# A change to a kernel

A Trainium2 kernel in raw Bass. Each change is traced through the code before it is run; then its result is given, and at the end why.

## The inputs

From the reference program:

~~~python
kernel_name = 'mk_lm_tower_d1_tok_ids1024_r4_47531c'
~~~

The reference program's inputs, by name, type and shape:

~~~text
x: int32 [32, 128]
L0_tok_weight: float32 [50257, 256]
L0_attn_q_proj: float32 [256, 256]
L0_attn_k_proj: float32 [256, 256]
L0_attn_v_proj: float32 [256, 256]
L0_attn_o_proj: float32 [256, 256]
L0_ffn_wg: float32 [256, 8]
L0_ffn_W1: float32 [8, 256, 1024]
L0_ffn_b1: float32 [8, 1024]
L0_ffn_W2: float32 [8, 1024, 256]
L0_ffn_b2: float32 [8, 256]
~~~

## The kernel

This version passes the check below. Parts that the changes do not touch are left out, as marked.

~~~python
from contextlib import ExitStack
import concourse.bass as bass
from concourse import mybir
P = 128
F32 = mybir.dt.float32
F32R = mybir.dt.float32r
BF16 = mybir.dt.bfloat16
U32 = mybir.dt.uint32
I32 = mybir.dt.int32
ALU = mybir.AluOpType
ACT = mybir.ActivationFunctionType
AX_X = mybir.AxisListType.X
EPS = 1e-5
Q_MASK = tuple(2.0 ** e for e in (116, 90, 64, 38, 12))
# ... lines 15 to 21 stand in the diff
        self.n, self.off, self.period = n, off, period
        self.slot = off % period
    def times(self, per, more=0):
        base = per * self.off + more
        return base if isinstance(self.n, int) else self.n * (per * self.period) + base
# ... lines 27 to 29 left out
    def back(self, k):
        return Turn(self.n, self.off - k, self.period)
def wait(engine, semaphore, value):
    if isinstance(value, int) and value <= 0:
        return
    engine.wait_ge(semaphore, value)
def hold(engine, semaphore, value):
    wait(engine, semaphore, value)
    if not isinstance(value, int):
        engine.nop(nofuse=True)
def lm_block(nc, x, table, wq, wk, wv, wo, wg, W1, b1, W2, b2, out):
    NB, S = x.shape
    D = table.shape[1]
    E, _, F = W1.shape
    H, DK = 16, D // 16
    N = NB * S
    CAP = int(N / E * 1.25) + 1
    KC = D // P
    GB = 2
    NG = NB // GB
    GT = GB * S
    QUADS = H // 4
    PARTS = 3
    KS_ROWS = 6 * DK
    SCALE = float(DK) ** -0.5
    NT = 6
    TS = -(-CAP // NT)
    TS += TS % 2
    SL = NT * TS
    NH = SL // 2
    FC = F // P
    NOWHERE = 1 << 20
    assert S == P and TS <= P and NH <= 512 and KC * F == FC * D
    slots = nc.dram_tensor("rows_of_slots", [E * SL, ROW], F32)
# ... lines 64 to 66 left out
    with ExitStack() as whole:
        def sb_in(scope):
            return lambda name, shape, dt: scope.enter_context(nc.sbuf_tensor(name, shape, dt))
        sb = sb_in(whole)
        def sem(name):
            return whole.enter_context(nc.semaphore(name))
        bank = {n: whole.enter_context(nc.psum_tensor(n, [P, 512], F32))
                for n in ("S0", "S1", "C0", "C1", "PV", "M0", "M1", "M2")}
        bS = [bank["S0"], bank["S1"]]
        bC = [bank["C0"], bank["C1"]]
        bPV, bM0, bM1, bM2 = bank["PV"], bank["M0"], bank["M1"], bank["M2"]
# ... lines 78 to 81 left out
        halfneg = sb("halfneg", [P, 8], F32)
# ... lines 83 to 116 left out
def attention_phase(nc, sb_in, sem, v):
    x, table, wq, wk, wv, wo, wg, b1, b2 = (v[n] for n in ("x", "table", "wq", "wk", "wv", "wo", "wg", "b1", "b2"))
    NB, S, D, E, H, DK, CAP, KC, GB, NG, GT, QUADS = (
        v[n] for n in ("NB", "S", "D", "E", "H", "DK", "CAP", "KC", "GB", "NG", "GT", "QUADS"))
    PARTS, KS_ROWS, SCALE, SL, FC, NOWHERE, N = (
        v[n] for n in ("PARTS", "KS_ROWS", "SCALE", "SL", "FC", "NOWHERE", "N"))
    slots, qparts, kparts, outf = (v[n] for n in ("slots", "qparts", "kparts", "outf"))
    bS, bC, bPV, bM0, bM1, bM2 = (v[n] for n in ("bS", "bC", "bPV", "bM0", "bM1", "bM2"))
    identf, biases, halfneg, raw, load_half = (
# ... lines 126 to 129 left out
    MASKS = 8
    Q_PAIRS = ((0, 0), (1, 2), (0, 1))
    K_PAIRS = ((1, 2), (0, 0), (0, 1))
    with ExitStack() as scope:
        sb = sb_in(scope)
        h = sb("h", [P, NB, ROW], F32)
        pos = [sb(f"pos{i}", [P, GB], U32) for i in range(2)]
        trib, constb = v["trib"], v["constb"]
# ... lines 138 to 157 stand in the diff
        rs1 = sb("rs1", [P, GB], F32)
        xn = sb("xn", [P, GB, D], F32)
        xth = sb("xth", [P, KC, GT], F32R)
        xtl = sb("xtl", [P, KC, GT], F32R)
# ... lines 162 to 167 left out
        va = [sb(f"va{i}", [P, GB, H, 2 * DK], F32) for i in range(RING)]
        mx = [sb(f"mx{i}", [P, H, GB], F32) for i in range(RING)]
        nm = [sb(f"nm{i}", [GB * H, S], BF16) for i in range(RING)]
        pt = [sb(f"pt{i}", [P, 4, S], F32) for i in range(4)]
        osb = [sb(f"os{i}", [P, QUADS, S], F32) for i in range(GB)]
        rec = sb("rec", [P, GB, H], F32)
        on = sb("on", [P, GB, D], F32)
        oth = sb("oth", [P, KC, GT], F32R)
# ... lines 176 to 185 stand in the diff
        oh = sb("oh", [P, GB, E], BF16)
        dl = sb("dl", [P, GB, E], F32)
        ex = sb("ex", [P, GB, E], F32)
        se = sb("se", [P, GB], F32)
# ... lines 190 to 193 left out
        d_x, d_w, d_c, d_init, v_ones = (sem(n) for n in ("d_x", "d_w", "d_c", "d_init", "v_ones"))
        d_g = [sem(f"d_g{i}") for i in range(RING)]
        d_qw, d_kw = sem("d_qw"), sem("d_kw")
        d_q = [sem(f"d_q{i}") for i in range(RING)]
        d_k = [sem(f"d_k{i}") for i in range(RING)]
        d_sh = [sem(f"d_sh{i}") for i in range(RING)]
        d_rows, d_slot, v_pos = v["d_rows"], v["d_slot"], v["v_pos"]
        g_set, g_cst, v_cst = sem("g_set"), sem("g_cst"), sem("v_cst")
        p_qmask, p_kmask, a_mask = sem("p_qmask"), sem("p_kmask"), sem("a_mask")
# ... lines 203 to 220 stand in the diff
            return Turn(n, off, RING)
        LAST = NG + AHEAD
# ... lines 223 to 242 stand in the diff
        def sync(sp):
            sp.dma_start(xi[:, :], x).then_inc(d_x, 16)
            for m, w in enumerate((wq, wk, wv, wo)):
                sp.dma_start(wraw[:, m], w.rearrange("(c p) d -> p c d", p=P)).then_inc(d_w, 16)
            sp.dma_start(wgs[:, :, :], wg.rearrange("(k p) e -> p k e", p=P)).then_inc(d_c, 16)
            sp.dma_start(bias_raw[0:E * FC, :], b1.rearrange("e (c p) -> (e c) p", p=P)).then_inc(d_c, 16)
            sp.dma_start(bias_raw[E * FC:, :], b2.rearrange("e (c p) -> (e c) p", p=P)).then_inc(d_c, 16)
            def stacks(parts, stacked, pairs, done):
                for r, (first, second) in enumerate(pairs):
# ... lines 252 to 254 left out
                    sp.dma_start(stacked[r:KS_ROWS:3, :, :], rows_of).then_inc(done, 16)
            def fixed_rows(i):
                for stack, rows_of, more in ((ks[i], kmask8, 1), (qs[i], qmask8, 2)):
                    sp.wait_ge(a_mask, more)
                    sp.dma_start(stack[KS_ROWS:, :, :].rearrange("p h t -> p (h t)").rearrange(
                                     "p (a c) -> p a c", c=MASKS * S),
                                 rows_of.unsqueeze(1).to_broadcast([P - KS_ROWS, H * GT // S // MASKS, MASKS * S])
                                 ).then_inc(d_fixed[i], 16)
            fixed_rows(0)
            fixed_rows(1)
            def step(n, i):
                g = group(n, i)
                if g:
                    hold(sp, pe_C, g.back(RING - 1).times(UNITS))
                    if g.off >= RING:
                        sp.dma_start(qs[g.slot][KS_ROWS:KS_ROWS + 1, :, :], qmask[0:H * GT // P, :]).then_inc(d_zero[g.slot], 16)
# ... lines 271 to 287 left out
                        sp.dma_start(slots[:, :].rearrange("(p a m) c -> p a (m c)", p=96, a=BLANKS)[:, c], blank
                                     ).then_inc(d_init, 16)
                if i == BLANKS + 1:
                    sp.wait_ge(d_init, 16 * BLANKS)
# ... lines 292 to 298 stand in the diff
                                 h[:, bass.ds(g.times(GB), GB), 0:D]).then_inc(d_rows, 16)
            steps(sp, step)
        def gpsimd(pool):
            pool.memset(identf[:, :], 0.0).then_inc(g_cst, 1)
# ... lines 303 to 307 left out
            pool.affine_select(out=trib[:, :], in_=trib[:, :], compare_op=ALU.is_ge, fill=0.0, base=0,
                               pattern=[[1, P]], channel_multiplier=-1).then_inc(g_set, 1)
            pool.iota(eps_of[:, :], pattern=[[0, GB], [1, E]], base=0, channel_multiplier=0).then_inc(g_set, 1)
            pool.iota(h[:, :, D + 3].bitcast(U32), pattern=[[P, NB]], base=0, channel_multiplier=1).then_inc(g_set, 1)
# ... lines 312 to 324 stand in the diff
                    pool.indirect_dma_start(out=h[:, b, 0:D], out_offset=None, in_=table,
                                            in_offset=bass.IndirectOffsetOnAxis(ap=idt[:, b:b + 1], axis=0)
                                            ).then_inc(d_g[g % RING], 16)
            def mask_rows():
                per, at = len(Q_MASK), KS_ROWS + 1
# ... lines 330 to 337 left out
                pool.affine_select(out=kmask[:, :], in_=kmask[:, :], compare_op=ALU.is_ge, fill=1.0, base=-at,
                                   pattern=[[0, S]], channel_multiplier=1).then_inc(p_kmask, 1)
# ... lines 340 to 347 left out
                                   ).then_inc(p_qmask, 1)
            gathers = list(range(NG))
            pool.wait_ge(v_idt, 1)
            for g in gathers[:2]:
# ... lines 352 to 359 stand in the diff
            del gathers[:1]
            def step(n, i):
                for s in range(UNITS):
                    g, u = shift_unit(n, i, s, C_LAG)
                    if g:
                        buf = pt[u % 4]
                        hold(pool, a_exp, g.times(UNITS, u + 1))
                        pool.affine_select(out=buf[:, :, :], in_=buf[:, :, :], compare_op=ALU.is_ge, fill=0.0,
                                           base=0, pattern=[[0, 4], [1, S]], channel_multiplier=-1
                                           ).then_inc(p_sel, 1)
                    g = group(n, i)
                    if g and s == 2:
                        wait(pool, a_q2, g.times(1, 1))
                        pool.tensor_tensor(qp[:, 2], qr[:, :, :], qp[:, 1], ALU.subtract).then_inc(p_q3, 1)
                    if g and s == 3:
                        wait(pool, a_k2, g.times(1, 1))
# ... lines 376 to 398 stand in the diff
            steps(pool, step)
        def scalar(act):
            for m in range(4):
                act.wait_ge(pe_w, m + 1)
# ... lines 403 to 408 stand in the diff
                    act.activation(dst.rearrange("p (a t) -> p a t", t=S),
                                   src[KS_ROWS:, :].unsqueeze(1).to_broadcast([P - KS_ROWS, MASKS, S]), ACT.Copy
                                   ).then_inc(a_mask, 1)
            def step(n, i):
                def scores(s):
                    g, u = shift_unit(n, i, s, C_LAG)
                    if g:
                        wait(act, pe_C, g.times(UNITS, u + 1))
                        wait(act, pe_PV, g.times(UNITS, u - 3))
                        act.activation(pt[u % 4][:, :, :], bC[u % 2][:, :].rearrange("p (j t) -> p j t", j=4),
                                       ACT.Exp, scale=SCALE).then_inc(a_exp, 1)
                def values(g, b):
                    if g:
                        wait(act, pe_PV, g.times(UNITS, 4 * b + 4))
                        act.activation(osb[b][:, :, :], bPV[:, :].rearrange("p (a t) -> p a t", a=QUADS),
                                       ACT.Copy).then_inc(a_os, 1)
# ... lines 425 to 429 left out
                def second_part(g, rest_done, parts, rest, second_done):
                    wait(act, rest_done, g.times(1, 1))
                    act.activation(parts[:, 1], rest[:, :, :], ACT.Copy).then_inc(second_done, 1)
                def from_bank(dst, src, done, g, signal):
# ... lines 434 to 462 stand in the diff
                scores(2)
                if g0:
                    second_part(g0, v_qr, qp, qr, a_q2)
                if g0:
# ... lines 467 to 473 left out
                if g2:
                    wait(act, pe_mT, g2.times(1, 1))
                    act.activation(nm[g2.slot][:, :], bM2[0:GB * H, 0:S], ACT.Copy, scale=-1.0).then_inc(a_nm, 1)
                    hold(act, a_nm, g2.times(1, 1))
                    hold(act, pe_C, g2.back(RING - 1).times(UNITS))
                    act.dma_start(qs[g2.slot][KS_ROWS:KS_ROWS + 1, :, :].rearrange("p h (b t) -> p (h b) t", b=GB),
# ... lines 480 to 501 stand in the diff
                for k in range(KC):
                    for b in range(GB):
                        at = (k * GB + b) * P
                        last = pe.transpose(dst[:, at:at + P], src[:, b, k * P:(k + 1) * P], identf[:, :])
                return last
# ... lines 507 to 513 left out
            pe.transpose(bM0[:, 0:NB], xf[:, :], identf[0:NB, 0:NB]).then_inc(pe_id, 1)
# ... lines 515 to 517 left out
            for m in range(4):
                dst = [bM1, bM2, bS[0], bS[1]][m]
                for k in range(KC):
                    for c in range(KC):
                        last = pe.transpose(dst[:, k * D + c * P:k * D + (c + 1) * P],
                                            wraw[:, m, c, k * P:(k + 1) * P], identf[:, :])
                last.then_inc(pe_w, 1)
# ... lines 525 to 539 stand in the diff
                pairs = [(a, b) for k in range(KC) for a, b in ((0, 0), (0, 1), (1, 0))]
                for m, (a, b) in enumerate(pairs):
                    k = m // 3
                    last = pe.matmul(dst, lhs[a](k), rhs[b](k), start=(m == 0), stop=(m == len(pairs) - 1))
                return last
# ... lines 545 to 550 left out
            def turn_values(dst, g, b):
                wait(pe, a_os, g.times(GB, b + 1))
                for a in range(QUADS):
                    last = pe.transpose(dst[:, a * P:(a + 1) * P], osb[b][:, a, :], identf[:, :])
                last.then_inc(pe_OT, 1)
            def step(n, i):
                for s in range(UNITS):
                    idle_work(bPV if i < NG else bS[0], FILL.get((i, s), 0))
                    g, u = shift_unit(n, i, s, S_LAG)
                    if g:
                        if u == 0:
                            wait(pe, d_q[g.slot], g.round(48, 48))
                            wait(pe, d_k[g.slot], g.round(48, 48))
                            wait(pe, d_fixed[g.slot], 32)
                            wait(pe, d_zero[g.slot], g.round(16))
                        dst, b = bS[u % 2], u // QUADS
                        wait(pe, v_mx, g.times(UNITS, u - 1))
# ... lines 568 to 572 left out
                        last.then_inc(pe_S, 1)
                    g, u = shift_unit(n, i, s, C_LAG)
                    if g:
# ... lines 576 to 578 left out
                        wait(pe, a_exp, g.times(UNITS, u - 1))
                        for j in range(4):
                            hh = (u % QUADS) * 4 + j
                            last = pe.matmul(bC[u % 2][:, j * S:(j + 1) * S],
                                             ks[g.slot][0:KS_ROWS + 1, hh, b * S:(b + 1) * S],
                                             qs[g.slot][0:KS_ROWS + 1, hh, b * S:(b + 1) * S], start=True, stop=True)
# ... lines 585 to 591 stand in the diff
                        wait(pe, v_on, g.times(GB, GB))
                        turn4(bM1, on).then_inc(pe_oT, 1)
# ... lines 594 to 606 stand in the diff
                    g = group(n, i + 1)
                    if g and s == 7:
                        if g.off == 1:
# ... lines 610 to 612 left out
                        wait(pe, v_on, g.back(4).times(GB, 1))
                        turn4(bM0, xn).then_inc(pe_T, 1)
                    g = group(n, i - 2)
                    if g and s == 4:
# ... lines 617 to 655 stand in the diff
                        pe.matmul(bM2[:, 2 * E:3 * E], onesb[:, :], oh[:, 0, :], start=True, stop=False)
                        pe.matmul(bM2[:, 2 * E:3 * E], onesb[:, :], oh[:, 1, :], start=False, stop=True
                                  ).then_inc(pe_rk, 1)
                    g = group(n, i)
                    if g and s == 1:
                        wait(pe, a_xth, g.times(1, 1))
                        wait(pe, v_xtl, g.times(1, 1))
                        project(bM0, 0).then_inc(pe_Q, 1)
                    g = group(n, i - 3)
                    if g and s == 6:
                        wait(pe, a_q1, g.times(1, 4) if group(n, i) else NG)
                        wait(pe, v_qr, g.times(1, 4) if group(n, i) else NG)
# ... lines 668 to 670 left out
                    if g:
                        b = u // QUADS
                        if u == 0:
                            wait(pe, a_V, g.times(1, 1))
                        if u % QUADS == 0:
                            wait(pe, a_os, g.times(GB, b))
                        wait(pe, p_sel, g.times(UNITS, u + 1))
                        for j in range(4):
                            hh = (u % QUADS) * 4 + j
                            last = pe.matmul(bPV[32 * j:32 * j + 32, (u % QUADS) * S:(u % QUADS + 1) * S],
                                             va[g.slot][:, b, hh, :], pt[u % 4][:, j, :], start=True, stop=True)
                        last.then_inc(pe_PV, 1)
            steps(pe, step)
            idle_work(bS[0], 44)
# ... lines 685 to 692 stand in the diff
            for i in range(RING):
                last = dve.memset(va[i][:, :, :, DK:2 * DK], 1.0)
            last.then_inc(v_cst, 1)
            dve.wait_ge(g_set, 4)
            dve.tensor_scalar(iota8[:, :, :], eps_of[:, :].rearrange("p (b e) -> p b e", b=GB), -float(E), None,
                              ALU.add).then_inc(v_cst, 1)
            dve.tensor_scalar(base[:, :], eps_of[:, 0:E], float(SL), -1.0, ALU.mult, ALU.add).then_inc(v_base, 1)
            dve.tensor_scalar(limit[:, :], eps_of[:, 0:E], float(SL), float(CAP - 1), ALU.mult, ALU.add
                              ).then_inc(v_cst, 1)
# ... lines 702 to 709 left out
            def stats(g, st, mean, var, ve, s_st, s_mv, s_ve):
# ... lines 711 to 718 left out
                dve.tensor_scalar(ve[:, :], var, EPS, None, ALU.add).then_inc(s_ve, 1)
            def normalise(g, dst, mean, rs, done):
                for b in range(GB):
                    last = dve.tensor_scalar(dst[:, b, :], h[:, GB * g.off + b, 0:D], mean(b), rs(b),
                                             ALU.subtract, ALU.mult)
                last.then_inc(done, 1)
# ... lines 725 to 730 stand in the diff
                normalise(g, xn, lambda b: mv1[:, b, 0:1], lambda b: rs1[:, b:b + 1], v_xn)
            g0 = group(0, 0)
# ... lines 733 to 743 stand in the diff
                    if g:
                        wait(dve, pe_S, g.times(UNITS, u + 1))
                        dve.tensor_reduce(mx[g.slot][:, 4 * (u % QUADS):4 * (u % QUADS) + 4, u // QUADS],
                                          bS[u % 2][:, :].rearrange("p (j t) -> p j t", j=4), AX_X, ALU.max
                                          ).then_inc(v_mx, 1)
                def low_part(g, dst, src, high, high_done, signal):
                    wait(dve, high_done, g.times(1, 1))
                    dve.tensor_tensor(dst[:, :, :], src[:, :].rearrange("p (k t) -> p k t", k=KC),
                                      high[:, :, :].bitcast(F32), ALU.subtract).then_inc(signal, 1)
                def rest_of(g, src, parts, rest, first_done, third_done, rest_done):
                    wait(dve, first_done, g.times(1, 1))
                    wait(dve, third_done, g.times(1))
                    dve.tensor_tensor(rest[:, :, :], src[:, :].rearrange("p (k t) -> p k t", k=KC), parts[:, 0],
                                      ALU.subtract).then_inc(rest_done, 1)
                def divide(g, b, bank):
                    src = bank[:, :].rearrange("p (h c) -> p h c", h=H)
                    wait(dve, pe_OT, g.times(GB, b + 1))
                    dve.reciprocal(rec[:, b, :], src[:, :, DK]).then_inc(v_rec, 1)
                    wait(dve, v_rec, g.times(GB, b + 1))
# ... lines 763 to 780 stand in the diff
                if g4:
                    divide(g4, 1, bM1)
                if g0:
# ... lines 784 to 787 left out
                maxima(4)
                if nxt and i > 1:
                    stats1(nxt)
# ... lines 791 to 799 stand in the diff
                if g3:
# ... lines 801 to 821 stand in the diff
                dve.tensor_reduce(first[:, :], leq[:, :, :], AX_X, ALU.min).then_inc(v_first, 1)
                wait(dve, v_first, g.times(1, 1))
                dve.tensor_tensor(oh[:, :, :], iota8[:, :, :], spread(first), ALU.is_equal).then_inc(v_oh, 1)
            def weigh(g):
                wait(dve, a_ex, g.times(1, 1))
                dve.tensor_reduce(se[:, :], ex[:, :, :], AX_X, ALU.add).then_inc(v_se, 1)
                wait(dve, v_se, g.times(1, 1))
                dve.reciprocal(h[:, bass.ds(g.times(GB), GB), D], se[:, :]).then_inc(v_w, 1)
            def place(g):
                wait(dve, pe_rk, g.times(1, 1))
                wait(dve, v_base, g.times(1, 1))
                rk = bM2[:, 0:GB * E].rearrange("p (b e) -> p b e", b=GB)
                dve.tensor_tensor(cn[:, :, :], rk, base[:, :].unsqueeze(1).to_broadcast([P, GB, E]), ALU.add
                                  ).then_inc(v_cn, 1)
                wait(dve, v_cn, g.times(1, 1))
                dve.tensor_tensor(base[:, :], bM2[:, GB * E:(GB + 1) * E], base[:, :], ALU.add).then_inc(v_base, 1)
                dve.tensor_tensor(over[:, :, :], cn[:, :, :], limit[:, :].unsqueeze(1).to_broadcast([P, GB, E]),
                                  ALU.is_gt).then_inc(v_over, 1)
                wait(dve, v_over, g.times(1, 1))
                dve.scalar_tensor_tensor(out=pl[:, :, :], in0=over[:, :, :], scalar=BIG, in1=cn[:, :, :],
                                         op0=ALU.mult, op1=ALU.add).then_inc(v_pl, 1)
                wait(dve, v_pl, g.times(1, 1))
                dve.tensor_tensor(pm[:, :, :], pl[:, :, :], oh[:, :, :], ALU.mult).then_inc(v_pm, 1)
                wait(dve, v_pm, g.times(1, 1))
                wait(dve, d_slot[g.slot % 2], 16 * GB * (g.off // 2))
                with nc.allow_low_precision(reason="slot numbers are whole and far below 2**24"):
                    dve.tensor_reduce(pos[g.slot % 2][:, :], pm[:, :, :], AX_X, ALU.add).then_inc(v_pos, 1)
            steps(dve, step)
        return {"sync": sync, "gpsimd": gpsimd, "scalar": scalar, "tensor": tensor, "vector": vector}
def expert_phase(nc, sb_in, sem, v):
    D, E, KC, F, FC, SL, NT, TS, NH, N = (v[n] for n in ("D", "E", "KC", "F", "FC", "SL", "NT", "TS", "NH", "N"))
    slots, outf, d_rows, d_slot, v_pos, NG = (v[n] for n in ("slots", "outf", "d_rows", "d_slot", "v_pos", "NG"))
    bS, bC, bPV, bM0, bM1, bM2 = (v[n] for n in ("bS", "bC", "bPV", "bM0", "bM1", "bM2"))
# ... lines 855 to 858 left out
    turn_bank = [bM0, bM1]
# ... lines 860 to 866 left out
    with ExitStack() as scope:
        sb = sb_in(scope)
# ... lines 869 to 871 left out
        xn = sb("xne", [TS, NT, D], F32)
        xh = [sb(f"xh{q}", [P, KC, SL], F32R) for q in range(2)]
        xl = [sb(f"xl{q}", [P, KC, SL], F32R) for q in range(2)]
        wh = [sb(f"weh{q}", [P, 2 * KC * F], F32R) for q in range(2)]
        wl = [sb(f"wel{q}", [P, 2 * KC * F], F32R) for q in range(2)]
# ... lines 877 to 883 left out
        a_xh, a_weh, a_gelu, a_hh, a_yt = (sem("a_" + n) for n in ("xh", "weh", "gelu", "hh", "yt"))
        v_exn, v_xl, v_wel, v_hl, v_ys = (sem("v_" + n) for n in ("exn", "xl", "wel", "hl", "ys"))
# ... lines 886 to 928 left out
        def scalar(act):
# ... lines 930 to 946 left out
            def step(n, i):
# ... lines 948 to 954 left out
                for u in range(NU):
                    wait(act, e_up, e.times(NU, u + 1))
                    hold(act, v_hl, e.times(NU, u - 3))
                    act.activation(gl[u % 4][:, :], up_bank[u % 4][:, 0:NH], ACT.Gelu,
                                   bias=biases[:, bass.ds(e.times(FC, u % FC), 1)]).then_inc(a_gelu, 1)
# ... lines 960 to 963 left out
                for v, count in enumerate((3, 2, 2, 1)):
# ... lines 965 to 970 left out
                    act.activation(yt[:, c, half * NH:(half + 1) * NH], down_bank[v % 2][:, 0:NH], ACT.Identity,
                                   bias=biases[:, bass.ds(e.times(KC, E * FC + c), 1)]).then_inc(a_yt, 1)
# ... lines 973 to 975 left out
        def tensor(pe):
            def turn(e, r):
                wait(pe, v_exn, e.times(NT, 2 * r + 2))
                wait(pe, v_xl, e.times(TURNS, r // 2))
                for k in range(KC):
                    for j in range(2):
                        at = (k * 2 + j) * TS
# ... lines 983 to 985 left out
            def back(e, j):
                wait(pe, a_yt, e.times(DOWN, KC * (1 + j // (NT // 2))))
                wait(pe, v_ys, e.times(NT, j - 1))
                if j < 2:
                    wait(pe, a_gelu, e.times(NU, NU))
                for c in range(KC):
                    last = pe.transpose(back_bank[j % 2][0:TS, c * P:(c + 1) * P], yt[:, c, j * TS:(j + 1) * TS],
                                        identf[:, :])
                last.then_inc(e_back, 1)
# ... lines 995 to 1044 left out
        def vector(dve):
# ... lines 1046 to 1058 left out
            def turned(e, r):
                wait(dve, a_xh, e.times(TURNS, r + 1))
                at = slice(2 * r * TS, 2 * (r + 1) * TS)
# ... lines 1062 to 1125 left out
~~~

## The check

Each version is built for the chip and then run in the instruction-level simulator with its race detector on. The run must end, and the outputs must be finite and agree with the reference within bounds. A version can fail by a data race, a semaphore race, a deadlock, NaN or inf, wrong values, a read of memory that it has not written, or a refusal by the build. The simulator fills memory that was never written with NaN and refuses most reads of bytes that still belong to an earlier tile. The race detector takes semaphore waits and drains, with what follows from them, as order. Queue order serves between TensorE's matmuls and transposes, except in the row-tile case below; on another engine it does not order a compute instruction's write after an earlier compute instruction's read, whatever the distance. It also counts as data races, when nothing orders them, two engines on one PSUM bank and 32-partition quadrant, reads included; two matmuls from different row tiles of one tiling mode into one bank and quadrant; and two Pool instructions in which different Q7 cores both read or both write the same 16 partitions, the cores being counted from each operand's start partition. A wait on an engine's compute instruction covers its earlier compute instructions. Most reads of SBUF or PSUM bytes last written under another tensor's name are refused, padding included.

## Change 1, to the kernel above

~~~diff
--- before.py
+++ after.py
@@ -15,7 +15,7 @@
 K_MASK = tuple(-(2.0 ** e) for e in (-93, -67, -41, -15, 11))
 RING = 4
 UNITS = 8
-AHEAD = 6
+AHEAD = 5
 ROW = 260
 class Turn:
     def __init__(self, n, off, period):
@@ -138,20 +138,25 @@
         onesb = sb("onesb", [P, P], BF16)
         qmask = sb("qmask", [P, S], BF16)
         kmask = sb("kmask", [P, S], BF16)
+        kmask8, qmask8 = (sb(f"{n}mask8", [P, MASKS * S], BF16)[KS_ROWS:, :] for n in "kq")
         eps_of = sb("eps_of", [P, GB * E], I32)
         iota8 = sb("iota8", [P, GB, E], F32)
         base = sb("base", [P, E], F32)
         limit = sb("limit", [P, E], F32)
         blank = raw[0][0:96, 0:SPREAD * ROW]
         wraw = raw[1][:, 0:4 * KC * D].rearrange("p (m c d) -> p m c d", m=4, c=KC)
-        wh = [sb(f"wh{m}", [P, KC, D], F32R) for m in range(4)]
-        wl = [sb(f"wl{m}", [P, KC, D], F32R) for m in range(4)]
+        wh = [sb(f"wh{m}", [P, KC, D + E * (m // 2)], F32R) for m in range(4)]
+        wl = [sb(f"wl{m}", [P, KC, D + E * (m // 2)], F32R) for m in range(4)]
         wgs = sb("wgs", [P, KC, E], F32)
+        wgc = sb("wgc", [P, KC, E], F32)
+        meanw = sb("meanw", [P, P], F32)
+        xg = sb("xg", [P, NB, E], F32)
+        std1 = sb("std1", [P, NB], F32)
+        lg = sb("lg", [P, GB, E], F32)
         bias_raw = sb("bias_raw", [E * (FC + KC), P], F32)
         xi = sb("xi", [NB, S], I32)
         xf = sb("xf", [NB, S], F32)
         idt = sb("idt", [P, NB], U32)
-        minus = sb("minus", [P, GB], F32)
         st1 = sb("st1", [P, GB, 6], F32)
         mv1 = sb("mv1", [P, GB, 2], F32)
         ve1 = sb("ve1", [P, GB], F32)
@@ -176,10 +181,6 @@
         otl = sb("otl", [P, KC, GT], F32R)
         st2 = sb("st2", [P, GB, 6], F32)
         ve2 = sb("ve2", [P, GB], F32)
-        mm2, mr2 = sb("mm2", [P, GB], F32), sb("mr2", [P, GB], F32)
-        xn2 = sb("xn2", [P, GB, D], F32)
-        x2t = sb("x2t", [P, KC, GT], F32)
-        kmask8, qmask8 = (t[KS_ROWS:, :, :].rearrange("p a b -> p (a b)").bitcast(BF16) for t in (x2t, xn2))
         lmax = sb("lmax", [P, GB], F32)
         leq = sb("leq", [P, GB, E], F32)
         first = sb("first", [P, GB], F32)
@@ -203,18 +204,17 @@
         d_zero, d_fixed = ([sem(f"{n}{i}") for i in range(RING)] for n in ("d_zero", "d_fixed"))
         v_xf, pe_id, v_idt, pe_w, a_wh, v_wl = (sem(n) for n in ("v_xf", "pe_id", "v_idt", "pe_w", "a_wh", "v_wl"))
         pe_bias, v_bias, v_blank = sem("pe_bias"), sem("v_bias"), sem("v_blank")
-        pe_T, pe_Q, pe_K, pe_V, pe_S, pe_mT, pe_C, pe_PV, pe_OT, pe_oT, pe_O, pe_x2T, pe_lg, pe_rk = (
-            sem("pe_" + n) for n in ("T", "Q", "K", "V", "S", "mT", "C", "PV", "OT", "oT", "O", "x2T", "lg", "rk"))
-        a_xn, a_xn2, a_xth, a_q1, a_q2, a_k1, a_k2, a_V, a_exp, a_nm, a_os, a_oth, a_x2t, a_ex = (
-            sem("a_" + n) for n in ("xn", "xn2", "xth", "q1", "q2", "k1", "k2", "V", "exp", "nm", "os", "oth", "x2t", "ex"))
+        pe_T, pe_Q, pe_K, pe_V, pe_S, pe_mT, pe_C, pe_PV, pe_OT, pe_oT, pe_O, pe_rk, pe_wg = (
+            sem("pe_" + n) for n in ("T", "Q", "K", "V", "S", "mT", "C", "PV", "OT", "oT", "O", "rk", "wg"))
+        a_xth, a_q1, a_q2, a_k1, a_k2, a_V, a_exp, a_nm, a_os, a_oth, a_wg, a_ex = (
+            sem("a_" + n) for n in ("xth", "q1", "q2", "k1", "k2", "V", "exp", "nm", "os", "oth", "wg", "ex"))
         v_st1, v_mv1, v_ve1, v_xn, v_xtl, v_qr, v_kr, v_mx, v_rec, v_on, v_otl = (
             sem("v_" + n) for n in ("st1", "mv1", "ve1", "xn", "xtl", "qr", "kr", "mx", "rec", "on", "otl"))
-        v_h1, v_st2, v_mv2, v_ve2, v_lmax, v_leq, v_first, v_dl, v_se, v_w = (
-            sem("v_" + n) for n in ("h1", "st2", "mv2", "ve2", "lmax", "leq", "first", "dl", "se", "w"))
+        v_h1, v_lg, v_wg, v_st2, v_mv2, v_ve2, v_lmax, v_leq, v_first, v_dl, v_se, v_w = (
+            sem("v_" + n) for n in ("h1", "lg", "wg", "st2", "mv2", "ve2", "lmax", "leq", "first", "dl", "se", "w"))
         v_oh, v_cn, v_over, v_pl, v_pm, v_base = (
             sem("v_" + n) for n in ("oh", "cn", "over", "pl", "pm", "base"))
-        p_q3, p_k3, p_sel, p_rs1, p_rs2, p_mm2, p_mr2 = (sem("p_" + n) for n in ("q3", "k3", "sel", "rs1", "rs2", "mm2", "mr2"))
-        v_minus = sem("v_minus")
+        p_q3, p_k3, p_sel, p_rs1, p_rs2, p_sd1 = (sem("p_" + n) for n in ("q3", "k3", "sel", "rs1", "rs2", "sd1"))
         def group(n, off):
             if isinstance(n, int) and not 0 <= off < NG:
                 return None
@@ -223,20 +223,18 @@
         def steps(eng, step):
             for i in range(LAST):
                 step(0, i)
-        def final(g):
-            return g.off == NG - 1
-        def turn_bank(g):
-            return bC[0] if final(g) else bM2
-        def logit_bank(g):
-            return bC[1] if final(g) else bM2
+        def value_bank(b):
+            return (bM1, bM2)[b]
         def shift_unit(n, i, s, lag):
             d, u = divmod(s - lag, UNITS)
             return group(n, i + d), u
         S_LAG, C_LAG, PV_LAG = UNITS + 4, 2 * UNITS + 7, 3 * UNITS + 1
+        def router_bank(at, count):
+            return bC[1][:, at * E:(at + count) * E].rearrange("p (k e) -> p k e", e=E)
         def weight_columns(w, m):
             bank = (bM1, bM2, bS[0], bS[1])[m]
             if m > 1:
-                return [(w[:, :, :], bank[:, :].rearrange("p (k d) -> p k d", k=KC))]
+                return [(w[:, :, 0:D], bank[:, :].rearrange("p (k d) -> p k d", k=KC))]
             return [(w[:, k, c * P:(c + 1) * P].rearrange("p (d j) -> p d j", d=DK),
                      bank[:, k * D:(k + 1) * D].rearrange("p (j c d) -> p c d j", c=KC, d=DK)[:, c])
                     for k in range(KC) for c in range(KC)]
@@ -292,7 +290,7 @@
                 if BLANKS < i <= BLANKS + 4 * KC:
                     e, quarter = divmod(i - BLANKS - 1, 2 * KC)
                     load_half[quarter // KC](sp, e, e, quarter % KC)
-                g = group(n, i - 6)
+                g = group(n, i - 5)
                 if g:
                     hold(sp, v_h1, g.times(1, 1))
                     sp.dma_start(outf[bass.ds(g.times(GT), GT), :].rearrange("(b p) c -> p b c", p=P),
@@ -312,13 +310,18 @@
             def store_slots(g, b):
                 if g.off == 0:
                     pool.wait_ge(d_init, 16 * BLANKS)
-                hold(pool, a_xn2, g.times(1, 1))
+                hold(pool, p_rs2, g.times(1, 1))
                 hold(pool, v_w, g.times(1, 1))
                 hold(pool, v_pos, g.times(1, 1))
                 pool.indirect_dma_start(out=slots[:, :],
                                         out_offset=bass.IndirectOffsetOnAxis(ap=pos[g.slot % 2][:, b:b + 1], axis=0),
                                         in_=h[:, GB * g.off + b, :], in_offset=None,
                                         bounds_check=E * SL - 1, oob_is_err=False).then_inc(d_slot[g.slot % 2], 16)
+            def factors(g):
+                wait(pool, v_ve1, g.times(1, 1))
+                pool.tensor_tensor(rs1[:, :], ve1[:, :], halfneg[:, 0:GB], ALU.pow).then_inc(p_rs1, 1)
+                wait(pool, p_rs1, g.times(1, 1))
+                pool.tensor_tensor(std1[:, GB * g.off:GB * (g.off + 1)], ve1[:, :], rs1[:, :], ALU.mult).then_inc(p_sd1, 1)
             def gather(g):
                 wait(pool, d_g[g % RING], 16 * GB * (g // RING))
                 for b in range(GB * g, GB * g + GB):
@@ -352,8 +355,7 @@
                 gather(g)
             del gathers[:2]
             pool.wait_ge(v_cst, 1)
-            pool.wait_ge(v_ve1, 1)
-            pool.tensor_tensor(rs1[:, :], ve1[:, :], halfneg[:, 0:GB], ALU.pow).then_inc(p_rs1, 1)
+            factors(group(0, 0))
             mask_rows()
             for g in gathers[:1]:
                 gather(g)
@@ -376,23 +378,16 @@
                         pool.tensor_tensor(kp[:, 2], kr[:, :, :], kp[:, 1], ALU.subtract).then_inc(p_k3, 1)
                     g = group(n, i + 1)
                     if g and s == (0 if i < 2 else 5):
-                        wait(pool, v_ve1, g.times(1, 1))
-                        pool.tensor_tensor(rs1[:, :], ve1[:, :], halfneg[:, 0:GB], ALU.pow).then_inc(p_rs1, 1)
+                        factors(g)
                     g = group(n, i - 4)
                     if g and s == 7:
                         wait(pool, v_ve2, g.times(1, 1))
-                        if g.off == 0:
-                            pool.wait_ge(v_minus, 1)
-                        pool.tensor_tensor(mm2[:, :], h[:, GB * g.off:GB * (g.off + 1), D + 1], minus[:, 0:GB], ALU.mult
-                                           ).then_inc(p_mm2, 1)
                         pool.tensor_tensor(h[:, GB * g.off:GB * (g.off + 1), D + 2], ve2[:, :], halfneg[:, 0:GB], ALU.pow
                                            ).then_inc(p_rs2, 1)
-                        wait(pool, p_rs2, g.times(1, 1))
-                        wait(pool, p_mm2, g.times(1, 1))
-                        pool.tensor_tensor(mr2[:, :], mm2[:, :], h[:, GB * g.off:GB * (g.off + 1), D + 2], ALU.mult
-                                           ).then_inc(p_mr2, 1)
-                    g = group(n, i - 6)
+                    g = group(n, i - (6 if i < NG + 4 else 5))
                     if g and s in (5, 7):
+                        if i == NG + 4:
+                            store_slots(g.back(1), s // 6)
                         store_slots(g, s // 6)
                     if isinstance(n, int) and gathers and s in (6, 7):
                         gather(gathers.pop(0))
@@ -403,6 +398,10 @@
                 for dst, src in weight_columns(wh[m], m):
                     last = act.activation(dst, src, ACT.Copy)
                 last.then_inc(a_wh, 1)
+            act.wait_ge(v_wg, 1)
+            act.activation(wh[2][:, :, D:], wgc[:, :, :], ACT.Copy).then_inc(a_wg, 1)
+            act.wait_ge(pe_wg, 2)
+            act.activation(wh[3][:, :, D:], router_bank(1, KC), ACT.Copy).then_inc(a_wg, 1)
             def spread_rows():
                 for dst, src, done in ((kmask8, kmask, p_kmask), (qmask8, qmask, p_qmask)):
                     act.wait_ge(done, len(Q_MASK) + 2)
@@ -434,29 +433,20 @@
                     wait(act, done, g.times(1, 1))
                     act.activation(dst[:, :, :], src[:, :].rearrange("p (k t) -> p k t", k=KC), ACT.Copy
                                    ).then_inc(signal, 1)
-                def second_norm(g):
-                    wait(act, p_mr2, g.times(1, 1))
-                    wait(act, pe_x2T, g.times(1))
-                    if g.off == 0:
-                        for ring in d_fixed:
-                            act.wait_ge(ring, 32)
-                    for b in range(GB):
-                        row = h[:, GB * g.off + b, :]
-                        last = act.activation(xn2[:, b, :], row[:, 0:D], ACT.Identity, bias=mr2[:, b:b + 1],
-                                              scale=row[:, D + 2:D + 3])
-                    last.then_inc(a_xn2, 1)
-                g0, g2, g3, g4, g5, g6 = (group(n, i - k) for k in (0, 2, 3, 4, 5, 6))
+                g0, g2, g3, g4, g5 = (group(n, i - k) for k in (0, 2, 3, 4, 5))
                 if g0:
                     from_bank(xth, bM0, pe_T, g0, a_xth)
                 if i == 0:
                     spread_rows()
                 scores(0)
-                if g6:
-                    wait(act, v_dl, g6.times(1, 1))
-                    act.activation(ex[:, :, :], dl[:, :, :], ACT.Exp).then_inc(a_ex, 1)
+                if g5:
+                    wait(act, v_dl, g5.times(1, 1))
+                    wait(act, p_rs2, g5.times(1, 1))
+                    for b in range(GB):
+                        last = act.activation(ex[:, b, :], dl[:, b, :], ACT.Exp,
+                                              scale=h[:, GB * g5.off + b, D + 2:D + 3])
+                    last.then_inc(a_ex, 1)
                 values(g4, 1)
-                if g5 and not final(g5):
-                    second_norm(g5)
                 scores(1)
                 if g0:
                     first_part(g0, pe_Q, bM0, qp, d_qw, a_q1)
@@ -480,22 +470,16 @@
                                   nm[g2.slot][:, :]).then_inc(d_sh[g2.slot], 16)
                 values(g3, 0)
                 scores(5)
-                if g5:
-                    if final(g5):
-                        wait(act, pe_lg, g5.times(1))
-                    if g5.off == 0:
-                        for ring in d_fixed:
-                            act.wait_ge(ring, 32)
-                    from_bank(x2t, turn_bank(g5), pe_x2T, g5, a_x2t)
                 scores(6)
                 scores(7)
-                if g4 and final(g4):
-                    second_norm(g4)
                 if g0:
                     wait(act, pe_V, g0.times(1, 1))
                     wait(act, pe_PV, g0.back(RING - 1).times(UNITS))
-                    act.activation(va[g0.slot][:, :, :, 0:DK].rearrange("p b h d -> p (b h) d"),
-                                   bM1[:, :].rearrange("p (c d) -> p c d", d=DK), ACT.Copy).then_inc(a_V, 1)
+                    for b in range(GB):
+                        act.activation(va[g0.slot][:, b, :, 0:DK],
+                                       value_bank(b)[:, 0:D].rearrange("p (h d) -> p h d", d=DK), ACT.Copy)
+                        last = act.activation(xg[:, GB * g0.off + b, :], value_bank(b)[:, D:D + E], ACT.Copy)
+                    last.then_inc(a_V, 1)
             steps(act, step)
         def tensor(pe):
             def turn4(dst, src):
@@ -525,15 +509,25 @@
             pe.wait_ge(d_c, 48)
             pe.transpose(bC[0][:, 0:E * (FC + KC)], bias_raw[:, :], identf[0:E * (FC + KC), 0:E * (FC + KC)]
                          ).then_inc(pe_bias, 1)
+            pe.wait_ge(v_cst, 2)
+            for c in range(KC):
+                last = pe.matmul(bC[1][:, 0:E], meanw[:, :], wgs[:, c, :], start=(c == 0), stop=(c == KC - 1))
+            last.then_inc(pe_wg, 1)
             pe.wait_ge(v_idt, 1)
             pe.wait_ge(v_xn, 1)
             turn4(bM0, xn).then_inc(pe_T, 1)
+            pe.wait_ge(v_wg, 1)
+            for k in range(KC):
+                for c in range(KC):
+                    last = pe.matmul(bC[1][:, (1 + k) * E:(2 + k) * E], wraw[:, 3, c, k * P:(k + 1) * P], wgc[:, c, :],
+                                     start=(c == 0), stop=(c == KC - 1))
+            last.then_inc(pe_wg, 1)
             idle_work(bPV, 7)
             pe.wait_ge(a_wh, 4)
             pe.wait_ge(v_wl, 4)
             pe.wait_ge(v_idt, 1)
             pe.wait_ge(v_bias, 1)
-            pe.wait_ge(v_cst, 4)
+            pe.wait_ge(v_cst, 5)
             pe.wait_ge(v_ones, 1)
             pe.wait_ge(g_set, 4)
             def passes(dst, lhs, rhs):
@@ -585,7 +579,7 @@
                         last.then_inc(pe_C, 1)
                     g = group(n, i - 4)
                     if g and s == 2:
-                        wait(pe, v_h1, g.times(1))
+                        wait(pe, v_lg, g.times(1))
                         wait(pe, a_V, g.times(1, 4) if group(n, i - 1) else NG)
                         turn_values(bM1, g, 1)
                     if g and s == 3:
@@ -594,13 +588,17 @@
                     g = group(n, i)
                     if g and s == 2:
                         wait(pe, a_nm, g.back(3).times(1, 1))
-                        wait(pe, v_base, g.back(6).times(1, 2))
+                        wait(pe, v_base, g.back(5).times(1, 2))
                         project(bM2, 1).then_inc(pe_K, 1)
                     if g and s == 7:
-                        wait(pe, v_h1, g.back(4).times(1, 1))
+                        wait(pe, v_lg, g.back(4).times(1, 1))
                         wait(pe, a_V, g.times(1))
+                        wait(pe, a_nm, g.back(2).times(1, 1))
+                        if g.off == 0:
+                            pe.wait_ge(a_wg, 2)
+                            pe.wait_ge(v_wg, 3)
                         for b in range(GB):
-                            last = passes(bM1[:, b * D:(b + 1) * D],
+                            last = passes(value_bank(b)[:, 0:D + E],
                                           [lambda k, t=t, b=b: t[:, k, b * S:(b + 1) * S] for t in (xth, xtl)],
                                           [lambda k, w=w: w[2][:, k, :] for w in (wh, wl)])
                         last.then_inc(pe_V, 1)
@@ -617,39 +615,23 @@
                         wait(pe, v_mx, g.times(UNITS, UNITS))
                         wait(pe, a_k1, g.times(1, 3) if group(n, i) else NG)
                         wait(pe, v_kr, g.times(1, 3) if group(n, i) else NG)
-                        wait(pe, v_base, g.back(4).times(1, 2))
+                        wait(pe, v_base, g.back(3).times(1, 2))
                         pe.transpose(bM2[0:GB * H, 0:S], mx[g.slot][:, :, :].rearrange("p h b -> p (h b)"), identf[:, :]).then_inc(pe_mT, 1)
                     g = group(n, i - 4)
                     if g and s == 5:
                         wait(pe, a_oth, g.times(1, 1))
                         wait(pe, v_otl, g.times(1, 1))
+                        wait(pe, a_nm, g.times(1, 3) if group(n, i - 2) else NG)
                         for b in range(GB):
-                            last = passes(bM1[:, b * D:(b + 1) * D],
+                            last = passes(value_bank(b)[:, 0:D + E],
                                           [lambda k, t=t, b=b: t[:, k, b * S:(b + 1) * S] for t in (oth, otl)],
                                           [lambda k, w=w: w[3][:, k, :] for w in (wh, wl)])
                         last.then_inc(pe_O, 1)
                     g = group(n, i - 5)
-                    if g and s == 5 and not final(g):
-                        wait(pe, a_xn2, g.times(1, 1))
-                        wait(pe, v_base, g.times(1, 1))
-                        wait(pe, a_nm, g.times(1, 4) if group(n, i - 2) else NG)
-                        turn4(bM2, xn2).then_inc(pe_x2T, 1)
-                    if g and s == 6:
-                        wait(pe, a_x2t, g.times(1, 1))
-                        for b in range(GB):
-                            for k in range(KC):
-                                last = pe.matmul(logit_bank(g)[:, b * E:(b + 1) * E], x2t[:, k, b * S:(b + 1) * S],
-                                                 wgs[:, k, :], start=(k == 0), stop=(k == KC - 1))
-                        last.then_inc(pe_lg, 1)
-                    g = group(n, i - 4)
-                    if g and s == 7 and final(g):
-                        wait(pe, a_xn2, g.times(1, 1))
-                        wait(pe, a_exp, UNITS * NG)
-                        turn4(turn_bank(g), xn2).then_inc(pe_x2T, 1)
-                    g = group(n, i - 6)
                     if g and s == 1:
                         wait(pe, v_oh, g.times(1, 1))
-                        wait(pe, v_dl, g.times(1, 1))
+                        wait(pe, a_V, g.times(1, 5) if group(n, i - 1) else NG)
+                        wait(pe, v_lg, g.times(1, 1))
                         pe.matmul(bM2[:, 0:E], trib[:, :], oh[:, 0, :], start=True, stop=True)
                         pe.matmul(bM2[:, E:2 * E], trib[:, :], oh[:, 1, :], start=True, stop=False)
                         pe.matmul(bM2[:, E:2 * E], onesb[:, :], oh[:, 0, :], start=False, stop=True)
@@ -685,8 +667,8 @@
         def vector(dve):
             dve.wait_ge(d_x, 16)
             dve.tensor_copy(xf[:, :], xi[:, :]).then_inc(v_xf, 1)
-            dve.memset(minus[:, :], -1.0).then_inc(v_minus, 1)
             dve.memset(halfneg[:, :], -0.5).then_inc(v_cst, 1)
+            dve.memset(meanw[:, :], 1.0 / D).then_inc(v_cst, 1)
             dve.memset(onesb[:, :], 1.0).then_inc(v_ones, 1)
             dve.wait_ge(pe_id, 1)
             dve.tensor_copy(idt[:, :], bM0[:, 0:NB]).then_inc(v_idt, 1)
@@ -725,6 +707,7 @@
             def stats1(g):
                 wait(dve, d_g[g.slot], g.round(16 * GB, 16 * GB))
                 hold(dve, v_xn, g.times(1))
+                wait(dve, p_sd1, g.times(1))
                 stats(g, st1, lambda b: mv1[:, b, :], mv1[:, :, 1], ve1, v_st1, v_mv1, v_ve1)
             def norm1(g):
                 wait(dve, p_rs1, g.times(1, 1))
@@ -733,11 +716,18 @@
             stats1(g0)
             low_weights(0)
             norm1(g0)
+            dve.wait_ge(pe_wg, 1)
+            dve.tensor_tensor(wgc[:, :, :], wgs[:, :, :], bC[1][:, 0:E].unsqueeze(1).to_broadcast([P, KC, E]),
+                              ALU.subtract).then_inc(v_wg, 1)
             for m in (1, 2, 3):
                 low_weights(m)
+            dve.wait_ge(a_wg, 2)
+            dve.tensor_tensor(wl[2][:, :, D:], wgc[:, :, :], wh[2][:, :, D:].bitcast(F32), ALU.subtract).then_inc(v_wg, 1)
+            dve.tensor_tensor(wl[3][:, :, D:], router_bank(1, KC), wh[3][:, :, D:].bitcast(F32), ALU.subtract
+                              ).then_inc(v_wg, 1)
             dve.wait_ge(pe_bias, 1)
             dve.tensor_copy(biases[:, :], bC[0][:, 0:E * (FC + KC)]).then_inc(v_bias, 1)
-            dve.wait_ge(v_cst, 4)
+            dve.wait_ge(v_cst, 5)
             def step(n, i):
                 def maxima(s):
                     g, u = shift_unit(n, i, s, S_LAG)
@@ -763,18 +753,18 @@
                     dve.tensor_tensor(on[:, b, :].rearrange("p (h d) -> p h d", h=H), src[:, :, 0:DK],
                                       rec[:, b, :].unsqueeze(2).to_broadcast([P, H, DK]), ALU.mult
                                       ).then_inc(v_on, 1)
-                g0, g3, g4, g5, g6, nxt = (group(n, i - k) for k in (0, 3, 4, 5, 6, -1))
+                g0, g3, g4, g5, nxt = (group(n, i - k) for k in (0, 3, 4, 5, -1))
                 if g0:
                     low_part(g0, xtl, bM0, xth, a_xth, v_xtl)
                 if i < 2:
                     stats1(nxt)
                     norm1(nxt)
                 maxima(0)
-                if g6:
-                    weigh(g6)
+                if g5:
+                    weigh(g5)
                 maxima(1)
-                if g6:
-                    place(g6)
+                if g5:
+                    place(g5)
                 if g0:
                     rest_of(g0, bM0, qp, qr, a_q1, p_q3, v_qr)
                 maxima(2)
@@ -791,9 +781,17 @@
                 maxima(5)
                 if g4:
                     wait(dve, pe_O, g4.times(1, 1))
-                    hg = h[:, bass.ds(g4.times(GB), GB), 0:D]
-                    dve.tensor_tensor(hg, bM1[:, :].rearrange("p (b d) -> p b d", b=GB), hg, ALU.add
-                                      ).then_inc(v_h1, 1)
+                    for b in range(GB):
+                        row = h[:, GB * g4.off + b, 0:D]
+                        last = dve.tensor_tensor(row, value_bank(b)[:, 0:D], row, ALU.add)
+                    last.then_inc(v_h1, 1)
+                    wait(dve, a_V, g4.times(1, 1))
+                    wait(dve, p_sd1, g4.times(1, 1))
+                    for b in range(GB):
+                        at = GB * g4.off + b
+                        last = dve.scalar_tensor_tensor(out=lg[:, b, :], in0=xg[:, at, :], scalar=std1[:, at:at + 1],
+                                                        in1=value_bank(b)[:, D:D + E], op0=ALU.mult, op1=ALU.add)
+                    last.then_inc(v_lg, 1)
                 if nxt and i > 1:
                     norm1(nxt)
                 maxima(6)
@@ -801,21 +799,20 @@
                     divide(g3, 0, bM0)
                 if g4:
                     wait(dve, v_h1, g4.times(1, 1))
-                    hold(dve, a_xn2, g4.times(1))
+                    wait(dve, p_rs2, g4.times(1))
                     b0 = GB * g4.off
                     stats(g4, st2, lambda b: h[:, b0 + b, D + 1:D + 3], h[:, b0:b0 + GB, D + 2], ve2, v_st2, v_mv2, v_ve2)
                 maxima(7)
-                if g5:
-                    route(g5)
+                if g4:
+                    route(g4)
             def spread(t):
                 return t[:, :].unsqueeze(2).to_broadcast([P, GB, E])
             def route(g):
-                lg = logit_bank(g)[:, 0:GB * E].rearrange("p (b e) -> p b e", b=GB)
-                wait(dve, pe_lg, g.times(1, 1))
-                dve.tensor_reduce(lmax[:, :], lg, AX_X, ALU.max).then_inc(v_lmax, 1)
+                wait(dve, v_lg, g.times(1, 1))
+                dve.tensor_reduce(lmax[:, :], lg[:, :, :], AX_X, ALU.max).then_inc(v_lmax, 1)
                 wait(dve, v_lmax, g.times(1, 1))
-                dve.tensor_tensor(leq[:, :, :], lg, spread(lmax), ALU.is_equal).then_inc(v_leq, 1)
-                dve.tensor_tensor(dl[:, :, :], lg, spread(lmax), ALU.subtract).then_inc(v_dl, 1)
+                dve.tensor_tensor(leq[:, :, :], lg[:, :, :], spread(lmax), ALU.is_equal).then_inc(v_leq, 1)
+                dve.tensor_tensor(dl[:, :, :], lg[:, :, :], spread(lmax), ALU.subtract).then_inc(v_dl, 1)
                 wait(dve, v_leq, g.times(2, 1))
                 dve.tensor_tensor(leq[:, :, :], leq[:, :, :], iota8[:, :, :], ALU.mult).then_inc(v_leq, 1)
                 wait(dve, v_leq, g.times(2, 2))
~~~

### Trace

1. The diff in order.
   - AHEAD goes from 6 to 5, so LAST = NG + 5.
   - kmask8/qmask8 get their own tensors. wh/wl 2 and 3 widen by E columns. New: wgc, meanw, xg, std1, lg. Gone: minus, mm2, mr2, xn2, x2t.
   - Semaphores: pe_wg, a_wg, v_wg, v_lg and p_sd1 are added; a_xn, a_xn2, a_x2t, pe_x2T, pe_lg, p_mm2, p_mr2 and v_minus leave.
   - value_bank = (bM1, bM2); router_bank lies in bC[1].
   - Sync: the outf store moves to i-5.
   - Pool: store_slots holds p_rs2; factors writes rs1 and std1; a doubled store_slots runs at i = NG+4.
   - Scalar: router copies into wh[2], wh[3]; exp with scale; second_norm and x2t removed; V evacuated per bank, with xg.
   - PE: mean and W' matmuls, V and O into bM1/bM2, logits and second transposes removed, rank moved to i-5.
   - Vector: wgc, wl tails, h1 per bank, lg, and weigh/place/route one step earlier.

2. Algebra. LN2 logits are rs2·(h1 − mean)·wg. With wgc = wg − column mean, they are rs2·(h1·wgc). h1 = x + o·Wo, so h1·wgc = x·wgc + o·(Wo·wgc). xn = (x − m)·rs1, so xn·wgc·std1 = x·wgc, because columns of wgc sum to zero; std1 = ve1·ve1^-0.5 = sqrt(ve1). The mean matmul with 1/D summed over c and partitions gives the column mean on every partition. Wo·wgc needs the contraction over Wo's output index: lhsT = wraw[:, 3, c, kP:(k+1)P].

3. Is that lhsT right? wraw[p, m, c, d] is w[c·P+p, d]: partition is the row. If h = o @ Wo, the wanted entry is sum_d Wo[r, d]·wgc[d, e], contraction over columns. The set-up transposes wraw to dst[:, k·D + c·P] = wraw[:, m, c, kP..].T, so dst[p, k, c·P+q] = w[c·P+q, k·P+p]. Hence wh[m][p, k, j] = w[j, kP+p]: the weights are used as x @ w.T. Then o·Wo.T·wgc = sum_j w[j, r]·wgc[j, e]; with j = c·P+p, lhsT = w[cP+p, kP+q]. The matmul contracts p and sums c, giving row kP+q. It matches. For m = 2, the tail is wgc[p, k, e] against xn row kP+p. It matches.

4. Column permutation: weight_columns for m > 1 is unpermuted, and m = 2,3 are V and O. Their shape is [P, KC, 0:D] of a wider row; low_weights is left out but takes weight_columns. Its wl destination is thereby sliced too.

5. Shapes. bank[:, :] split into k, d by KC gives d = 512/KC; values earlier filled b·D in a 512 column bank with GB = 2, and `KC * F == FC * D` with D = 2P gives D = 256, KC = 2. D+E columns is 264 if E = 8; one bank holds 512. Router columns 0..3E of bC[1] also fit. iota8 and eps_of only suggest E, but bias_raw's E·(FC+KC) ≤ 128 bounds it.

6. Matmul dtype: passes uses F32R on both sides. N = D+E is even for even E. The mean matmul has F32 lhsT and rhs, as transposes with wraw do. It is legal.

7. Setup order. The first pe_wg matmul waits v_cst ≥ 2: the first increments on v_cst are halfneg, then meanw (DVE, queue order), then va and others. Are all v_cst increments from DVE? printed ones are: halfneg 1, meanw 2, va 3, iota8 4, limit 5. The old waits of 4 become 5. Pool's `pool.wait_ge(v_cst, 1)` needs halfneg, first still. The wgs load is covered by `pe.wait_ge(d_c, 48)`, unless later increments exist; all three loads total 48.

8. Setup deadlock? ACT: the loop over m waits pe_w only, then v_wg ≥ 1. DVE reaches v_wg after low_weights(0), norm1(g0) and pe_wg 1. PE gives pe_wg 1 after pe_w 4 and bias; v_cst needs nothing from PE beyond printed pe_id. norm1 needs p_rs1: factors on Pool needs v_ve1 from stats1, plus v_cst. Then PE's turn4(bM0, xn), v_wg 1, second pe_wg; ACT a_wg 2; DVE low_weights(1..3) needs a_wh; then a_wg 2. PE's pe_wg 2 needs v_wg 1 only, no cycle. ACT's a_wh is done before v_wg is awaited.

9. Bank checks in setup. bC[1] is written by PE (mean, columns 0:E), read by DVE after pe_wg 1; then PE writes columns E..3E after v_wg 1. ACT reads after pe_wg 2, DVE after a_wg 2. First scores into bC[1] come in step C_LAG = 23, i.e. i = 2. PE waits a_wg 2 and v_wg 3 at g.off = 0, s = 7. idle_work uses bPV. All PSUM access is ordered. bC[0] holds the bias transpose, read by DVE under pe_bias.

10. V evacuation. V at (i, s=7) writes bM1 and bM2. bM1 needs v_lg of group i-4 (g.back(4).times(1,1)) and a_V of the previous group. bM2's other users include K at s=2 (read by a_k1 on ACT and v_kr on DVE) and mT at s=4, read by nm on ACT: wait a_nm of i-2 printed. mT at s=4 of group i-2 waits a_k1 and v_kr `times(1,3)`, i.e. group i. So K's readers are covered while mT exists, i-2 ≥ 0. For i = 0 and 1, g.back(2) yields nonpositive counts; V then writes bM2 with the K readers uncovered. Is a_k1 covered otherwise? The question is whether PE at i = 0, s = 7 overwrites K of group 0.

11. Lines between: at s=6, the `group(n, i - 3)` block is absent for i = 0. s=7 also has the block for group i+1: the wait lines `if g.off == 1:` followed by three left-out lines. turn4(bM0, xn) for group 1 there overwrites bM0, the Q bank. That block stands after V in program order? It is printed later in the code (`group(n, i + 1)`, after V). The omitted lines follow V anyhow. So before V: waits d_q for scores, S_LAG = 12, i.e. i = 1, s = 4, on group 0: `wait(pe, d_q[g.slot], 48)`, `d_k`. For i = 1 K of group 0 is covered, but not of group 1. At i = 0, s = 7 what follows K on PE? Nothing printed: V waits a_V 0, v_lg ≤ 0, a_nm ≤ 0, a_wg 2, v_wg 3.

12. Readers of bM2 at i = 0: ACT first_part of K, after scores(2) (its line is in the left-out 467-473), and DVE rest_of. Those are `a_k1` and `v_kr`. Without a wait, V after K races in bM2. Does a projection wait lie in `project`, in the left-out 545-550? It could only help the next project, before it writes. Q's waits do not help V, since Q at s=1 precedes.

13. Order of a different kind: a_xth/v_xtl waits precede Q only. The projections' parts: is K read from bM2 at all? `project(bM2, 1)` and mT's waits on a_k1, v_kr `if group(n, i)` confirm that both read bM2. For i ≥ 2 mT supplies them. At i = 0, 1 nothing printed does. However, the s=7 order: is the `group(n, i)` V block fed by an s=4 block, `group(n, i - 2)`? It gives None for i < 2, since `0 <= off < NG` fails.

14. Counter-test: could a wait sit at lines 594-597? Lines 585-591 to 594 are printed contiguous; the V block has no gap: `for b in range(GB)` follows the v_wg wait directly. The s=3 block belongs to i-4. The left-out 576-578 sit in C units (i ≥ 2), 568-572 in S units, first at i = 1, s = 4. At i = 0 no PE wait on a_k1 or v_kr exists between K and V, save 668-670 inside the PV units, later still.

15. DVE's v_wg 3 precedes its step 0, ACT's a_wg 2 likewise, so neither orders the K reads. Before the change V went to bM1 alone, so bM2 had no such writer at i = 0.

16. Other places. O at s=5 into bM2 waits a_nm of i-2 and, past the last group, `NG`. Ranks at s=1 wait a_V of i-1 and v_lg of i-5; K at s=2 waits v_base `back(5)`, second increment after cn. V's h1 reads finish by v_lg. lg's overwrite by the next group follows route and dl on DVE with v_lg waits. ex's scale waits p_rs2. kmask8 starts at partition 96, written by ACT before the DMA, under a_mask.

17. Forecast: the unordered pair is PE's V write to bM2 against ACT and DVE reading K, at i = 0 and 1. The detector would report it; the values could also be overwritten. The remaining doubt is only in the unseen lines, none of which lie between K and V at i = 0. A data race is expected first.

Verdict before the run: it fails with a data race (chance of passing: 20 in 100).

### Result

The version failed with a data race.

~~~text
PsumBankConflict: PSUM bank conflict (core 0): Activation READ(M2) and the earlier PE WRITE(M2) both use PSUM bank 7, partitions 0-31, and nothing orders them: the earlier instruction is PE instruction #80 and engine Activation is only synchronized with PE instructions through #68.
Prior Instruction I-3487 :  PE Matmult out=[dt.float32@M2_set:[[512, 128], [1, 264]]] in=[dt.float32r@wh2_set+264:[[528, 128], [1, 264]], dt.float32r@xtl_set+384:[[512, 128], [1, 128]]] start_tensor_calc=False stop_tensor_calc=True tile_size=(128, 128) tile_position=(0, 0)  update:S[pe_V]++1
Current Instruction I-1430 : ACT Activation wait:S[pe_K]>=1 out=[dt.bfloat16@kp_set:[[1536, 128], [1, 512]]] in=[dt.float32@M2_set:[[512, 128], [1, 512]], 0, 1, 0] func=ActivationFunctionType.Copy  update:S[a_k1]++1
~~~

## Trying a fix

Steps 10 to 15 found it: PE I-3487 (#80), updating pe_V, writes value_bank(1), M2, while ACT I-1430, waiting only for pe_K, reads K there for a_k1; Activation knows PE through #68. V must wait for both K readers, a_k1 and v_kr, of its group.

~~~diff
--- before.py
+++ after.py
@@ -594,4 +594,6 @@
                         wait(pe, v_lg, g.back(4).times(1, 1))
                         wait(pe, a_V, g.times(1))
+                        wait(pe, a_k1, g.times(1, 1))
+                        wait(pe, v_kr, g.times(1, 1))
                         wait(pe, a_nm, g.back(2).times(1, 1))
                         if g.off == 0:
~~~

Both reads of K are now ordered before V at groups 0 and 1; from group 2 on, mT asks for the same counts. Neither reader appears to need this V, so no cycle is likely. Q's wait for a_xth covers the previous V evacuation before K, and the printed rank and O waits cover theirs. The main risk is a fault hidden until now, such as another overlap after group 1, the new store order or a left-out wait. Chance of passing: 77 in 100.

The patched version passed the check.

The run confirms that the two waits order both of K's readers before V writes M2, and the check found no further fault; the patched version was not run on a chip. The patch cures the fault and keeps the change. The waits stand before both halves of V, so the half for bM1, which did not race with those reads, is now held behind them as well. It likely repeats order in group 1, and no run tested either wait alone.

## Why change 1 failed

The deciding rule, from the check's text and the message, is that two engines on one PSUM bank and quadrant need an order between them, reads included. Before the change V wrote only bM1, so these reads needed no wait before V. The PSUM page of the Trainium skill says that such a meeting raises an error and spoils reads, and V may also replace K before it is copied, so the fault is real on a chip.

The trace in hindsight. The forecast before the first run was right. Steps 10 to 15 decided it for i = 0.

Step 9 is false: "First scores into bC[1] come in step C_LAG = 23, i.e. i = 2". At i = 2, s = 7, u = 0 goes to bC[0]; u = 1 reaches bC[1] at i = 3, s = 0.

Step 13's "At i = 0, 1 nothing printed does", like what steps 10, 11 and 17 say of i = 1, passes over the scores' v_mx wait, which needs 2 at i = 1, s = 7. The vector engine's K read likely precedes those maxima and itself waits a_k1, but its call is left out. So i = 1 is likely covered; it was not run alone.

Step 14's "inside the PV units" misplaces lines 668-670: they stand before that block's `if g:`. Step 16 gives the wrong reason for lg's overwrite: the v_lg wait in `route` comes before the reads of lg and cannot order them before the next write. The later `wait(dve, v_leq, g.times(2, 2))` does, since it covers the reads for lmax, leq and dl that stand before the counted instruction. Steps 11 to 14 rested partly on left-out lines, which the first result settles for i = 0. The patched version does not show which of its two waits was needed.

To carry over. When a write is moved into a PSUM bank whose earlier contents another engine reads, check that the waits ahead of it on its engine, its own or those of earlier blocks, with what follows from them, cover those readers in every trip, above all in the first trips, where blocks for earlier groups do not run and `back(k)` counts are not positive.
